# A change to a kernel

A Trainium2 kernel in raw Bass. Each change is traced through the code before it is run; then its result is given, and at the end why.

## The inputs

From the reference program:

~~~python
kernel_name = 'mk_flamingo_gated_d1_seqx_r2_4d1db9'
~~~

The reference program's inputs, by name, type and shape:

~~~text
x: float32 [8, 512, 512]
ctx_1024: float32 [8, 512, 512]
g_xattn: float32 [1]
g_ffn: float32 [1]
L0_xattn_Wq: float32 [512, 512]
L0_xattn_bq: float32 [512]
L0_xattn_Wk: float32 [512, 512]
L0_xattn_bk: float32 [512]
L0_xattn_Wv: float32 [512, 512]
L0_xattn_bv: float32 [512]
L0_xattn_Wo: float32 [512, 512]
L0_xattn_bo: float32 [512]
L0_ffn_Wr: float32 [512, 8]
L0_ffn_br: float32 [8]
L0_ffn_W1: float32 [8, 512, 2048]
L0_ffn_b1: float32 [8, 2048]
L0_ffn_W2: float32 [8, 2048, 512]
L0_ffn_b2: float32 [8, 512]
~~~

## The kernel

This version passes the check below. Parts that the changes do not touch are left out, as marked.

~~~python
import math
from contextlib import ExitStack
import concourse.bass as bass
from concourse import mybir
B, S, D = 8, 512, 512
H, HD = 16, 32
E, F = 8, 2048
N = B * S
CAP = math.ceil(1.2 * N / E)
P = 128
KT = D // P
NT = N // P
NG = H // 4
MT = F // P
C = -(-CAP // P)
CHUNK_ORDER = (C - 1,) + tuple(range(C - 1))
EPS = 1e-5
SX = 16.0
SW = 256.0
SQ = 16.0
SA = 64.0
f32, f16, bf16, i32 = mybir.dt.float32, mybir.dt.float16, mybir.dt.bfloat16, mybir.dt.int32
ALU = mybir.AluOpType
ACT = mybir.ActivationFunctionType
AX = mybir.AxisListType
VP = 5
# ... lines 27 to 34 stand in the diff
UNITS = 4 * NG
LAG_B, LAG_C = 6, 7
SLOTS = UNITS + LAG_C
LN_SLOT = 1
QK_FIRST, QK_SLOT = 4, (0, 1, 3, 4)
V_FIRST, V_SLOT = 2, (5, 6)
X2T_SLOT, PARTS_SLOT, LG_SLOT = 2, 4, 5
STORE_GROUP = 1
GROUP_END = [LAG_C + 4 * g + 3 for g in range(NG)]
PAIRS, PT_UNITS = 4, 5
SUMS = {10: (("pair", 0),), 12: (("pair", 1),), 14: (("pair", 2),), 16: (("pair", 3),), 17: (("unit", 8),),
        18: (("unit", 9), ("unit", 10)), 19: (("unit", 11),), 20: (("unit", 12), ("unit", 13)),
        21: (("unit", 14),), 22: (("unit", 15),)}
SUM_ORDER = [term for slot in sorted(SUMS) for term in SUMS[slot]]
SUM_COUNT = len(SUM_ORDER)
GROUP_SUMS = [[i for i, (kind, n) in enumerate(SUM_ORDER) if n // (2 if kind == "pair" else 4) == g] for g in range(NG)]
SUMS_END = [max(slot for slot in SUMS for term in SUMS[slot] if SUM_ORDER.index(term) in GROUP_SUMS[g]) for g in range(NG)]
GROUP_NORM = [16, 18, 20, 23]
GROUP_SPLIT = [17, 19, 21, 23]
X_NORM_SLOT = (5, 5, 6, 6)
def chunk_rows(c):
    return min(P, CAP - c * P)
def later_qk(s):
    return [QK_FIRST + j for j, slot in enumerate(QK_SLOT) if slot == s]
def sum_of_unit(u):
    return SUM_ORDER.index(("pair", u // 2) if u < 2 * PAIRS else ("unit", u))
def later_v(s):
    return [V_FIRST + j for j, slot in enumerate(V_SLOT) if slot == s]
# ... lines 63 to 65 left out
        self.before, self.per, self.at = [0] * 8, [0] * 8, {}
# ... lines 67 to 70 left out
        before, per, at = self.before, self.per, self.at
        self.before = [b + rounds * p for b, p in zip(before, per)]
# ... lines 73 to 77 left out
def layer_kernel(nc, x, ctx_in, g_x, g_f, Wq, bq, Wk, bk, Wv, bv, Wo, bo, Wr, br, W1, b1, W2, b2, out):
# ... lines 79 to 86 left out
    with stack:
        def sem(name):
            return stack.enter_context(nc.semaphore(name))
        def holder(es):
            return lambda name, shape, dt: es.enter_context(nc.sbuf_tensor(name, shape, dt))
        keep = holder(stack)
        ident = keep("ident", [P, P], f32)
# ... lines 94 to 102 left out
        psum = stack.enter_context(nc.psum_tensor("psum", [P, 8, 512], f32))
# ... lines 104 to 146 left out
        w1 = sb("w1", [P, 2, KT, F], f16)
        w2 = sb("w2", [P, 2, MT, D], f16)
        stage = sb("stage", [P, 2, F], f32)
        xg = sb("xg", [P, C, 2 * D], f16)
        xgT = sb("xgT", [P, 2 * KT, C * P], f16)
# ... lines 152 to 156 left out
        b1c = sb("b1c", [P, E, MT], f32)
        ident16 = sb("ident16", [P, P], f16)
        hot = sb("hot", [P, NT, P], bf16)
        iota_p = sb("iota_p", [P, P], bf16)
        slot_p = sb("slot_p", [P, E, NT], f32)
        c_of = sb("c_of", [P, E, NT], f32)
        parts = sb("parts", [P, E, NT, VP], bf16)
        c_row = sb("c_row", [P, C], f32)
        p_e = sb("p_e", [P, NT], f32)
        mask_e = sb("mask_e", [P, NT, C], bf16)
        val_e = sb("val_e", [P, NT, VW], bf16)
# ... lines 168 to 178 left out
        r = {n: free_rows[:, i * NT * E:(i + 1) * NT * E] for i, n in enumerate(names)}
        rs = {n: free_rows[:, len(names) * NT * E + i * NT:len(names) * NT * E + (i + 1) * NT]
              for i, n in enumerate("m1 z rz s1 m2 s2".split())}
        tile_no = sr("tile_no", [P, NT], f32)
        row_no = sr("row_no", [P, NT], f32)
# ... lines 184 to 199 left out
        hT = sb("hT", [P, 2, MT, CAP], f16)
# ... lines 201 to 251 left out
        def use(key, b):
            return use_last(key) if isinstance(b, int) and b == B - 1 else use_loop(key, b)
        def use_before(key, b):
            return use_last(key) if isinstance(b, int) and b == B else use_loop(key, b, back=1)
        bank_full = [sem(f"bank_full{i}") for i in range(8)]
        bank_read = [sem(f"bank_read{i}") for i in range(8)]
        def claim(pe, where, key, b=0):
            bank, n = where(key, b)
            if not (isinstance(n, int) and n == 0):
                pe.wait_ge(bank_read[bank], n)
            return psum[:, bank, :], bank_full[bank]
        def filled(eng, where, key, b=0):
            bank, n = where(key, b)
            eng.wait_ge(bank_full[bank], n + 1)
            return psum[:, bank, :], bank_read[bank]
        def read_by_last(where, key, b=0):
            bank, _ = where(key, b)
            return psum[:, bank, :], bank_read[bank]
# ... lines 270 to 300 left out
        r_in, r_consts, r_step, r_tanh, r_exp = (sem(n) for n in ("r_in", "r_consts", "r_step", "r_tanh", "r_exp"))
        bits_ready, masks_ready = sem("bits_ready"), sem("masks_ready")
        gT_full, cnt_ready, cnt_summed, next_ready, round_step = (
            sem(n) for n in ("gT_full", "cnt_ready", "cnt_summed", "next_ready", "round_step"))
# ... lines 305 to 309 left out
        chunk_hi = sem("chunk_hi")
        chunk_split = sem("chunk_split")
# ... lines 312 to 314 left out
        xg_in, xgT_full, xgT_read = sem("xg_in"), sem("xgT_full"), sem("xgT_read")
        xgT_in = sem("xgT_in")
        h_full, h_read, h_hi, h_ready = (sem(n) for n in ("h_full", "h_read", "h_hi", "h_ready"))
        y_full, b2_in, y_biased, y_ready, y_added = (sem(n) for n in ("y_full", "b2_in", "y_biased", "y_ready", "y_added"))
        block = stack.enter_context(nc.Block())
        PARTS = ((0, 0), (0, 1), (1, 0))
        ROWS = (("hi", "lo", "hi"), ("hi", "hi", "lo"))
        CHUNKS = ((0, 308), (308, CAP))
        def settle(eng):
            eng.sem_inc(settled, 1)
        def stack_heads(eng, b, i):
            which, m = QK_ORDER[i]
            n = "qk".index(which)
# ... lines 328 to 330 left out
            for rows, part in enumerate(ROWS[n]):
                src = qk_rows[n, m, ("hi", "lo").index(part)].rearrange("(j d) s -> d j s", j=4)
# ... lines 333 to 345 left out
        def bank16_rows(k):
            return psum[:, k, :].bitcast(f16).rearrange("p (i q) -> p i q", q=P)
        @block.sync
        def _(sp):
# ... lines 350 to 355 left out
            for n, v in enumerate((bq, bk, bv)):
# ... lines 357 to 384 left out
            def batch(b, first, last):
                if not last:
                    if first:
# ... lines 388 to 395 left out
                for g in range(NG):
                    sp.wait_ge(mrow_ready, NG * b + g + 1)
                    rows = stk[96:98, 0, 4 * g:4 * g + 4, :].rearrange("o h (t a q) -> o (h t) a q", t=KT, a=4)
                    for a in range(4):
                        sp.dma_start(rows[:, :, a, :], mrow[32 * a:32 * a + 32, g, :]).then_inc(mrow_in[g], 16)
                    if g == 0:
                        for i in range(QK_FIRST + 2, NQ):
                            stack_heads(sp, b, i)
                    if not last and g == NG - 1:
                        inputs_turned(b, 0)
                        inputs_turned(b, 1)
                    if g == STORE_GROUP:
                        if not first:
                            store_rows(b)
                            sp.wait_ge(x1_stored, 16 * KT * b)
                            sp.wait_ge(x2n_ready, KT * b)
                        settle(sp)
                        sp.dma_start(xres[:, :, :], x_b[b]).then_inc(xres_in, 16)
            batch(0, True, False)
            with sp.Fori(1, B - 1) as b:
                batch(b, False, False)
            batch(B - 1, False, True)
            store_rows(B)
            attention_over(sp)
            stores_over(sp)
# ... lines 421 to 427 stand in the diff
                for i in two:
                    chunk(8 * e + i, i, W1[e, i * P:(i + 1) * P, :], 1)
            def tokens_turned(n):
                sp.wait_ge(xg_in, 16 * C * n)
                settle(sp)
                sp.wait_ge(h_full, 2 * MT * n)
                settle(sp)
                for c in range(C):
                    sp.dma_start(xgT[:, :, c * P:(c + 1) * P], xg[:, c, :], transpose=True).then_inc(xgT_in, 16)
            for i in range(4):
                if i >= 2:
                    sp.wait_ge(chunk_in[i % 2], 16)
                sp.dma_start(first_stage(i), W1[0, i * P:(i + 1) * P, :]).then_inc(chunk_in[i % 2], 16)
            def expert(e, last):
                if isinstance(e, int) and e == 0:
                    for c in range(C):
                        sp.wait_ge(xg_first[c], 16)
                for i in range(4):
                    chunk(8 * e + 4 + i, i, W2[e, i * 4 * P:(i + 1) * 4 * P, :], 4)
                    if i == 1:
                        sp.wait_ge(y_biased, C * e)
                        sp.dma_start(b2b[:, :], b2[bass.ds(e, 1), :].to_broadcast((P, D))).then_inc(b2_in, 16)
                if not last:
                    w1_chunks(e + 1, (0, 1))
                    tokens_turned(e + 1)
# ... lines 453 to 458 left out
        def _(pool):
            g = nc.gpsimd
            g.memset(ident[:, :], 0.0).then_inc(ident_zero, 1)
# ... lines 462 to 465 left out
            g.affine_select(out=ident[:, :], in_=ident[:, :], compare_op=ALU.not_equal, fill=1.0, base=0,
# ... lines 467 to 482 left out
            g.tensor_copy(same_e[:, :].rearrange("p (t e) -> p t e", e=E),
                          expert_of[:, :].rearrange("p (o e) -> p o e", o=1).to_broadcast((P, NT // 2, E))).then_inc(masks_ready, 1)
            pool.wait_ge(masks_ready, 1)
            g.affine_select(out=rows_above[:, :].rearrange("p (t e) -> p t e", e=E),
                            in_=same_e[:, :].rearrange("p (t e) -> p t e", e=E), compare_op=ALU.is_gt, fill=0.0, base=0,
                            pattern=[[E, NT // 2], [0, E]], channel_multiplier=-1).then_inc(masks_ready, 1)
            def batch(b, first, last):
                heads_stacked(pool, b)
                for i, (which, m) in enumerate(QK_ORDER):
                    if i in (0, 2) and not first:
                        for tt in (i, i + 1):
                            inverse_deviation(1, tt, KT * b + (tt - KT))
                    n = "qk".index(which)
# ... lines 496 to 539 left out
            g.iota(tile_no[:, :], pattern=[[1, NT]], channel_multiplier=0, **iota).then_inc(r_consts, 1)
            g.iota(row_no[:, :], pattern=[[0, NT]], channel_multiplier=1, **iota).then_inc(r_consts, 1)
# ... lines 542 to 544 left out
            g.tensor_copy(ident16[:, :], ident[:, :]).then_inc(r_consts, 1)
            pool.wait_ge(r_consts, 9)
            for k, numbers in enumerate((tile_no, row_no)):
                g.tensor_copy(parts[:, :, :, k], numbers[:, :].rearrange("p (o t) -> p o t", o=1).to_broadcast(
                    (P, E, NT))).then_inc(r_consts, 1)
# ... lines 550 to 555 left out
            def gather(n):
                pool.wait_ge(tab_read, 2 * n + 2)
                if isinstance(n, int) and n == 1:
                    pool.wait_ge(xgT_full, C)
                elif not isinstance(n, int):
                    pool.wait_ge(xgT_in, 16 * C * n - 16 * C)
                settle(pool)
                for c in range(C):
                    landed = xg_first[c] if isinstance(n, int) and n == 0 else xg_in
# ... lines 565 to 568 left out
            def expert(e, last):
                if not last:
                    gather(e + 1)
                for i, c in enumerate(CHUNK_ORDER):
# ... lines 573 to 586 left out
        def _(act):
# ... lines 588 to 621 left out
            def batch(b, last):
                rows, parts, logits = router_copy(use, b, b)
                def queries_keys(i):
                    which, m = QK_ORDER[i]
                    n = "qk".index(which)
# ... lines 627 to 648 left out
                for t in range(SLOTS + 1):
# ... lines 650 to 661 left out
                    for hf in range(2):
                        if 0 <= u < UNITS:
# ... lines 664 to 670 left out
                            s.activation(pt_units[u % PT_UNITS][:, hf, :, :], psum[:, bank:bank + 2, :], ACT.Exp,
# ... lines 672 to 678 left out
                    if t in GROUP_END[:-1]:
                        gr = GROUP_END.index(t)
                        act.wait_ge(pv_done, UNITS * b + 4 * gr + 4)
                        act.wait_ge(norm_done, NG * b + max(gr - 1, 0))
                        s.activation(osum[:, gr % 2, 0, :], psum[:, 6, :], ACT.Copy).then_inc(osum_ready, 1)
                    if t in SUMS_END[:-1]:
                        gr = SUMS_END.index(t)
                        act.wait_ge(sums_done, SUM_COUNT * b + (GROUP_SUMS[gr][-1] + 1))
                        act.wait_ge(norm_done, NG * b + max(gr - 1, 0))
                        s.activation(osum[:, gr % 2, 1, :], psum[:, 7, :], ACT.Copy).then_inc(sums_ready, 1)
                    if last and t == GATING[0] + 1:
                        act.wait_ge(r_step, R_LOGITS)
                        s.activation(r["prob"][:, 0:T_LAST * E], r["d"][:, 0:T_LAST * E], ACT.Exp).then_inc(r_exp, 1)
                    if t in GROUP_SPLIT:
                        gr = GROUP_SPLIT.index(t)
# ... lines 694 to 703 left out
            for part, (t0, t1) in enumerate(LAST_PARTS):
# ... lines 705 to 711 left out
            act.wait_ge(r_step, R_GATES + R_LOGITS)
            s.activation(r["prob"][:, T_LAST * E:], r["d"][:, T_LAST * E:], ACT.Exp).then_inc(r_exp, 1)
            ps, read = filled(act, post, "b1")
            s.activation(b1c[:, :, :], ps[:, 0:P].rearrange("p (e m) -> p e m", e=E), ACT.Copy).then_inc(read, 1)
            def split_chunk(n, i, which):
                act.wait_ge(chunk_in[i % 2], 8 * n + 16 - 8 * (i % 2))
                dst = w1[:, 0, i, :] if which == 1 else w2[:, 0, 4 * i:4 * i + 4, :].rearrange("p k d -> p (k d)")
                s.activation(dst, stage[:, i % 2, :], ACT.Copy, scale=SW).then_inc(chunk_hi, 1)
            def first_hi(i):
                act.wait_ge(chunk_in[i % 2], 16 * (i // 2) + 16)
                s.activation(w1[:, 0, i, :], first_stage(i), ACT.Copy, scale=SW).then_inc(chunk_hi, 1)
            first_hi(0)
            first_hi(1)
            act.wait_ge(r_step, 2 * R_GATES)
            act.wait_ge(r_tanh, 1)
            gs = r["gs"][:, :].rearrange("p (t e) -> p e t", e=E)
            s.activation(r["gs"][:, :], r["g"][:, :], ACT.Copy, scale=tgf[:, 1:2]).then_inc(parts_ready, 1)
            for k in range(2, VP):
                if k == 2:
                    act.wait_ge(parts_ready, 1)
                else:
                    act.wait_ge(parts_left, k - 2)
                s.activation(parts[:, :, :, k], gs, ACT.Copy).then_inc(parts_ready, 1)
            first_hi(2)
            first_hi(3)
            copied(act, post, "b1")
            def expert(e, last):
# ... lines 739 to 745 stand in the diff
                    act.wait_ge(h_read, 2 * MT * e + 2 * m + 2)
                    s.activation(hT[:, 0, m, :], h32[:, m % 4, :], ACT.Copy).then_inc(h_hi, 1)
                    if m % 4 == 0:
                        act.wait_ge(y_full, C * e)
                        split_chunk(8 * e + 4 + m // 4, m // 4, 2)
                if not last:
                    for i in range(4):
                        split_chunk(8 * e + 8 + i, i, 1)
            expert(0, False)
            with act.Fori(1, E - 1) as e:
                expert(e, False)
            expert(E - 1, True)
        @block.vector
        def _(dve):
            v = nc.vector
            v.memset(wr[:, :, :], 0.0).then_inc(wr_zero, 1)
            dve.wait_ge(consts_ready, 4)
            v.reduce_sum(pick[:, :], ident[:, :].rearrange("p (k e) -> p e k", e=32)[:, 0:E, :], AX.X).then_inc(pick_ready, 1)
            def norm_stats(which, tt, n, src):
                v.bn_stats(stats[:, which, tt, :], src).then_inc(ln_stats[which], 1)
                dve.wait_ge(ln_stats[which], n + 1)
                settle(dve)
                v.bn_aggr(mv[:, which, tt, :], stats[:, which, tt, :]).then_inc(ln_mv[which], 1)
            def normalise(which, tt, n, src, dst, done):
                dve.wait_ge(ln_rstd[which], n + 1)
                v.tensor_scalar(dst, src, mv[:, which, tt, 0:1], rstd[:, which, tt:tt + 1],
                                ALU.subtract, ALU.mult).then_inc(done, 1)
            v.reduce_sum(expert_of[:, :], ident[:, :].rearrange("p (t e) -> p e t", e=E), AX.X).then_inc(pick_ready, 1)
            dve.wait_ge(consts_ready, 6)
            for i in range(ROUNDS):
                v.tensor_scalar(bits[:, i, :], col_no[:, :], BITS - 2 - 2 * i, None, ALU.logical_shift_left).then_inc(bits_ready, 1)
# ... lines 777 to 808 left out
            def scaled_logits(t0, t1, n):
                ts = slice(t0, t1)
                logits = lg[:, 1:, :].rearrange("p b (t e) -> p (b t) e", e=E)
                v.scalar_tensor_tensor(d[:, ts, :], logits[:, ts, :], 1.0 / SX, each_tile(brb[:, :], t0, t1), ALU.mult, ALU.add).then_inc(r_step, 1)
                dve.wait_ge(r_step, n + 1)
                v.reduce_max(m1[:, ts], d[:, ts, :], AX.X).then_inc(r_step, 1)
                dve.wait_ge(r_step, n + 2)
                v.tensor_tensor(d[:, ts, :], d[:, ts, :], over_e(m1, t0, t1), ALU.subtract).then_inc(r_step, 1)
                dve.wait_ge(r_step, n + 3)
                v.scalar_tensor_tensor(score[:, ts, :], d[:, ts, :], 0.0, each_tile(first8[:, :], t0, t1), ALU.is_ge, ALU.mult).then_inc(r_step, 1)
            def first_choice(t0, t1, n):
                ts = slice(t0, t1)
                dve.wait_ge(r_step, n + 4)
                v.reduce_max(s1[:, ts], score[:, ts, :], AX.X).then_inc(r_step, 1)
                dve.wait_ge(r_step, n + 5)
                v.tensor_tensor(hot1[:, ts, :], score[:, ts, :], over_e(s1, t0, t1), ALU.is_equal).then_inc(r_step, 1)
                dve.wait_ge(r_exp, 1 if n == 0 else 2)
                v.reduce_sum(z[:, ts], prob[:, ts, :], AX.X).then_inc(r_step, 1)
                dve.wait_ge(r_step, n + 6)
                v.scalar_tensor_tensor(d[:, ts, :], hot1[:, ts, :], -FLOOR, d[:, ts, :], ALU.mult, ALU.add).then_inc(r_step, 1)
                dve.wait_ge(r_step, n + 7)
                v.reciprocal(rz[:, ts], z[:, ts]).then_inc(r_step, 1)
            def second_choice(t0, t1, n):
                ts = slice(t0, t1)
                dve.wait_ge(r_step, n + 8)
                v.reduce_max(m2[:, ts], d[:, ts, :], AX.X).then_inc(r_step, 1)
                dve.wait_ge(r_step, n + 9)
                v.tensor_tensor(prob[:, ts, :], prob[:, ts, :], over_e(rz, t0, t1), ALU.mult).then_inc(r_step, 1)
                dve.wait_ge(r_step, n + 10)
                v.tensor_tensor(d[:, ts, :], d[:, ts, :], over_e(m2, t0, t1), ALU.subtract).then_inc(r_step, 1)
                dve.wait_ge(r_step, n + 12)
                v.scalar_tensor_tensor(score[:, ts, :], d[:, ts, :], 0.0, each_tile(first8[:, :], t0, t1), ALU.is_ge, ALU.mult).then_inc(r_step, 1)
            def chosen_gates(t0, t1, n):
                ts = slice(t0, t1)
                dve.wait_ge(r_step, n + 13)
                v.reduce_max(s2[:, ts], score[:, ts, :], AX.X).then_inc(r_step, 1)
                dve.wait_ge(r_step, n + 14)
                v.tensor_tensor(hot2[:, ts, :], score[:, ts, :], over_e(s2, t0, t1), ALU.is_equal).then_inc(r_step, 1)
                dve.wait_ge(r_step, n + 15)
                v.tensor_tensor(hot1[:, ts, :], hot1[:, ts, :], hot2[:, ts, :], ALU.add).then_inc(r_step, 1)
                dve.wait_ge(r_step, n + R_GATES - 1)
                v.tensor_tensor(gate[:, ts, :], prob[:, ts, :], hot1[:, ts, :], ALU.mult).then_inc(r_step, 1)
            def batch(b, last):
# ... lines 852 to 856 left out
                def inverse_sums(g):
# ... lines 858 to 860 left out
                    else:
                        dve.wait_ge(sums_done, SUM_COUNT * b + SUM_COUNT)
                        dve.wait_ge(norm_done, NG * b + g)
                        sums = psum[:, 7, :]
                    v.transpose(turned_sums[:, :], sums).then_inc(sums_turned, 1)
                    dve.wait_ge(sums_turned, NG * b + g + 1)
                    own = mx[:, NT // 2 * g:NT // 2 * g + NT // 2]
# ... lines 868 to 870 left out
                    v.transpose(osum[:, g % 2, 1, :].rearrange("p (c k) -> p c k", k=32),
                                own.rearrange("p (c o) -> p c o", o=1).to_broadcast((P, NT // 2, 32))).then_inc(rinv_done, 1)
# ... lines 873 to 877 left out
                for t in range(SLOTS + 1):
# ... lines 879 to 909 left out
                    if t in GROUP_NORM:
                        g = GROUP_NORM.index(t)
# ... lines 912 to 916 left out
                        v.tensor_tensor(t32[:, :], osum[:, g % 2, 0, :] if g < NG - 1 else psum[:, 6, :], osum[:, g % 2, 1, :],
# ... lines 918 to 950 left out
            v.reduce_sum(group[:, :], ident[:, :].rearrange("p (j r) -> p r j", r=VW), AX.X).then_inc(select_ready, 1)
            scaled_logits(T_LAST, NT, R_GATES)
# ... lines 953 to 955 left out
            first_choice(T_LAST, NT, R_GATES)
            second_choice(T_LAST, NT, R_GATES)
            chosen_gates(T_LAST, NT, R_GATES)
            gates_T = psum[:, 2, 0:2 * P]
            dve.wait_ge(r_consts, R_CONSTS)
            dve.wait_ge(bits_ready, ROUNDS)
            dve.wait_ge(gT_full, 2)
            for i in range(ROUNDS):
# ... lines 964 to 977 left out
                v.scalar_tensor_tensor(chosen[:, :, 0:n], psum[:, 1, 0:4].rearrange("p (k o) -> p k o", o=1).to_broadcast((P, 4, n)),
# ... lines 979 to 983 left out
            for kind, compare in enumerate((ALU.is_gt, ALU.is_equal)):
                for half in range(2):
                    j = 2 * kind + half
                    with nc.allow_low_precision(reason="counts up to P, exact in bfloat16"):
                        v.tensor_scalar(marks[:, j, 1:P + 1], gates_T[:, half * P:(half + 1) * P], tau[:, :], None, compare,
                                        ALU.add, accum_out=totals[:, j:j + 1]).then_inc(marks_ready, 1)
            dve.wait_ge(rows_summed, 1)
            v.tensor_tensor(marks[:, :, 0:1], psum[:, 3, 0:4].rearrange("p (j o) -> p j o", o=1),
                            first_kept[:, :].rearrange("p (j o) -> p j o", o=1), ALU.add).then_inc(kept_step, 1)
            v.tensor_scalar(room[:, :], psum[:, 3, 4:5], -1.0, float(CAP), ALU.mult, ALU.add).then_inc(kept_step, 1)
# ... lines 994 to 1005 left out
            pos_e = by_expert(psum[:, 2, 0:NT * E])
# ... lines 1007 to 1013 left out
            def take_expert(n):
                dve.wait_ge(tab_summed, n)
                v.tensor_copy(p_e[:, :], slot_p[:, n, :]).then_inc(val_ready, 1)
                v.tensor_tensor(mask_e[:, :, :], c_of[:, n, :].rearrange("p (t o) -> p t o", o=1).to_broadcast((P, NT, C)),
                                c_row[:, :].rearrange("p (o c) -> p o c", o=1).to_broadcast((P, NT, C)),
                                ALU.is_equal).then_inc(val_ready, 1)
                dve.wait_ge(val_ready, 3 * n + 2)
                v.tensor_tensor(val_e[:, :, 0:VP * C].rearrange("p t (k c) -> p t k c", c=C),
                                mask_e[:, :, :].rearrange("p t (o c) -> p t o c", o=1).to_broadcast((P, NT, VP, C)),
                                parts[:, n, :, :].rearrange("p t (k o) -> p t k o", o=1).to_broadcast((P, NT, VP, C)),
                                ALU.mult).then_inc(val_ready, 1)
            def hot_rows(t):
                v.tensor_scalar(hot[:, t, :], iota_p[:, :], p_e[:, t:t + 1], None, ALU.is_equal).then_inc(hot_ready, 1)
            def copy_table(n):
                dve.wait_ge(tab_summed, n + 1)
                dve.wait_ge(tab_full, n)
                v.tensor_copy(by_tile[:, :], psum[:, 5, 0:P]).then_inc(tab_copied, 1)
            def read_table(n):
                dve.wait_ge(tab_full, n + 1)
                dve.wait_ge(idx_kept, 2 * n)
                if not (isinstance(n, int) and n < 2):
                    dve.wait_ge(xg_in, 16 * C * n - 16 * C)
                v.tensor_copy(idx_new[:, :], psum[:, 5, 256:256 + C]).then_inc(tab_read, 1)
                v.tensor_copy(gate_new[:, :], psum[:, 5, 256 + C:256 + 2 * C]).then_inc(tab_read, 1)
            def split_quarter(n, i, q, which):
                if q == 0:
                    dve.wait_ge(chunk_hi, n + 1)
                cols = slice(q * F // 4, (q + 1) * F // 4)
# ... lines 1042 to 1049 stand in the diff
            def copy_chunk(c):
                dve.wait_ge(xgT_full, c + 1)
                v.tensor_copy(xgT[:, :, c * P:(c + 1) * P], bank16_rows(6 + c % 2)).then_inc(xgT_read, 1)
            dve.wait_ge(parts_ready, VP - 1)
            take_expert(0)
            for t in range(NT):
                hot_rows(t)
# ... lines 1057 to 1089 stand in the diff
                dve.wait_ge(idx_kept, 2 * e + 2)
                for i, c in enumerate(CHUNK_ORDER):
                    rows = chunk_rows(c)
                    if more >= 1 and i < 4:
                        for q in range(4):
                            split_quarter(8 * e + 8 + i, i, q, 1)
                    dve.wait_ge(y_full, C * e + i + 1)
                    dve.wait_ge(y_ready, C * e + i)
                    v.scalar_tensor_tensor(y32[0:rows, :], psum[0:rows, Y_BANK[i], :], 1.0 / SW, b2b[0:rows, :],
                                           ALU.mult, ALU.add).then_inc(y_biased, 1)
                    dve.wait_ge(y_biased, C * e + i + 1)
                    v.tensor_scalar(y[0:rows, c, :], y32[0:rows, :], gate_now[0:rows, c:c + 1], None, ALU.mult).then_inc(y_ready, 1)
            expert(0, 2)
            with dve.Fori(1, E - 2) as e:
                expert(e, 2)
            expert(E - 2, 1)
            expert(E - 1, 0)
        @block.tensor
        def _(pe):
            t_ = nc.tensor
            def product(dst, pairs):
                for i, (lhsT, rhs) in enumerate(pairs):
                    last = t_.matmul(dst, lhsT, rhs, start=(i == 0), stop=(i == len(pairs) - 1))
                return last
            def transposes(dst, srcs):
                for i, src in enumerate(srcs):
                    last = t_.transpose(dst[:, i * P:(i + 1) * P], src, ident[:, :])
# ... lines 1117 to 1121 left out
            t_.transpose(dst[:, 0:12], bias_rows[:, :], ident[0:12, 0:12]).then_inc(full, 1)
# ... lines 1123 to 1139 left out
            def router(where, b, n):
# ... lines 1141 to 1145 left out
                def parts():
# ... lines 1147 to 1150 left out
                    for kt in range(KT):
                        last = t_.matmul(dst[32 * kt:32 * kt + 32, :], wr[:, kt, :], x2nT[:, kt, :], start=True, stop=True)
                    last.then_inc(full, 1)
                def logits():
                    copied(pe, where, "lg_parts", b)
                    dst, full = claim(pe, where, "lg", b)
                    for tt in range(KT):
                        last = t_.matmul(dst[:, tt * E:(tt + 1) * E], lg_parts[:, tt * P:(tt + 1) * P], pick[:, :],
# ... lines 1159 to 1161 left out
            def batch(b, last_batch, first=False):
                rows, parts, logits = router(use, b, KT * b)
                def queries_keys(i, halves=range(2)):
                    which, m = QK_ORDER[i]
                    n = "qk".index(which)
                    if m == 0 and first:
                        for kt in range(KT):
                            copied(pe, pre, ("actT", n, kt))
                    if m == 0 and not first:
# ... lines 1171 to 1174 left out
                    for kt in [2 * half + j for half in halves for j in range(2)]:
                        for wp, xp in PARTS:
                            last = t_.matmul(psum[:, bank, :], wT[:, n, wp, kt, m * P:(m + 1) * P], actT[:, n, xp, kt, :],
                                             start=(kt == 0 and (wp, xp) == (0, 0)),
                                             stop=(kt == KT - 1 and (wp, xp) == (1, 0)))
                    if 1 in halves:
                        last.then_inc(bank_full[bank], 1)
                def scores(s, qt):
                    if s < UNITS:
                        dst, full = claim(pe, use, ("S", s, qt), b)
                        t_.matmul(dst, stk[0:96, 0, s, qt * P:(qt + 1) * P], stk[0:96, 1, s, :],
                                  start=True, stop=True).then_inc(full, 1)
                def less_maxima(u, hf):
                    if 0 <= u < UNITS:
                        g, kt = u // 4, u % 4
                        _, full = claim(pe, use, ("ST", u, hf), b)
                        for j in range(2):
                            h = 4 * g + 2 * hf + j
                            last = t_.matmul(psum[:, 2 + 2 * hf + j, :], stk[0:98, 1, h, kt * P:(kt + 1) * P],
                                             stk[0:98, 0, h, :], start=True, stop=True)
                        last.then_inc(full, 1)
                def with_values(u):
                    if 0 <= u < UNITS:
                        g, kt = u // 4, u % 4
                        for j in range(4):
                            h = 4 * g + j
                            last = t_.matmul(psum[32 * j:32 * j + 32, 6, :], v32[:, kt, HD * h:HD * h + HD],
                                             pt_units[u % PT_UNITS][:, j // 2, j % 2, :], start=(kt == 0), stop=(kt == KT - 1))
                        last.then_inc(pv_done, 1)
                def with_ones(s):
                    for kind, n in SUMS.get(s, ()):
                        i = SUM_ORDER.index((kind, n))
                        terms = next(t for t in GROUP_SUMS if i in t)
                        gr = GROUP_SUMS.index(terms)
# ... lines 1209 to 1213 left out
                        for j in range(4):
                            last = t_.matmul(psum[32 * j:32 * j + 32, 7, :], ones32[:, :], src[:, j // 2, j % 2, :],
                                             start=(i == terms[0]), stop=(i == terms[-1]))
                        last.then_inc(sums_done, 1)
                def values(tt, halves=range(2)):
# ... lines 1219 to 1221 left out
                    for kt in [2 * half + j for half in halves for j in range(2)]:
                        for xp, wp in PARTS:
                            last = t_.matmul(psum[:, bank, :], actT[:, 1, xp, kt, tt * P:(tt + 1) * P], wT[:, 2, wp, kt, :],
                                             start=(kt == 0 and (xp, wp) == (0, 0)),
                                             stop=(kt == KT - 1 and (xp, wp) == (1, 0)))
                    if 1 in halves:
                        last.then_inc(bank_full[bank], 1)
                def filling(s, half):
                    for i in later_qk(s):
                        queries_keys(i, (half,))
                    if s == X2T_SLOT:
                        rows((2 * half, 2 * half + 1))
                    if (s, half) == (PARTS_SLOT, 1):
                        parts()
                    for tt in later_v(s):
                        values(tt, (half,))
                    if (s, half) == (LG_SLOT, 1):
# ... lines 1239 to 1243 left out
                if first:
# ... lines 1245 to 1280 left out
                for gs in (range(KT - 1), range(KT - 1, KT)):
                    for tt in range(KT):
# ... lines 1283 to 1285 left out
                        for kt in gs:
                            if tt == 0:
                                pe.wait_ge(a_ready, NG * b + kt + 1)
                            for ap, wp in PARTS:
                                last = t_.matmul(psum[:, bank, :], aT[:, ap, kt, tt * P:(tt + 1) * P], wT[:, 3, wp, kt, :],
                                                 start=(kt == 0 and (ap, wp) == (0, 0)),
                                                 stop=(kt == KT - 1 and (ap, wp) == (1, 0)))
                        if gs[0] == KT - 1:
                            last.then_inc(bank_full[bank], 1)
            batch(0, False, True)
            with pe.Fori(1, B - 1) as b:
                batch(b, False)
            batch(B - 1, True)
            def keep_clock(times):
                for _ in range(times):
                    t_.matmul(psum[:, 7, :], wT[:, 0, 0, 0, 0:P], wT[:, 0, 0, 0, :], start=True, stop=True)
            keep_clock(14)
            for tt in range(KT):
                pe.wait_ge(x2n_ready, KT * (B - 1) + tt + 1)
                dst, full = claim(pe, post, ("x2T", tt))
                transposes(dst, [x2n[:, tt, kt * P:(kt + 1) * P] for kt in range(KT)]).then_inc(full, 1)
                keep_clock((6, 1, 2, 0)[tt])
            dst_lg, lg_full = claim(pe, post, "lg")
            for part, (t0, t1) in enumerate(LAST_PARTS):
                copied(pe, post, ("x2T", t1 - 1))
                dst, full = claim(pe, post, ("lg_parts", part))
                for kt in range(KT):
                    last = t_.matmul(dst[32 * kt:32 * kt + 32, 0:(t1 - t0) * P], wr[:, kt, :], x2nT[:, kt, t0 * P:t1 * P],
                                     start=True, stop=True)
                last.then_inc(full, 1)
            for part, (t0, t1) in enumerate(LAST_PARTS):
                copied(pe, post, ("lg_parts", part))
                for tt in range(t0, t1):
# ... lines 1319 to 1330 stand in the diff
                pe.wait_ge(cnt_ready, 3 * i + 3)
                t_.matmul(psum[:, 1, 0:4], same_e[:, :], cnt[:, :], start=True, stop=True).then_inc(cnt_summed, 1)
            pe.wait_ge(marks_ready, 4)
            t_.matmul(psum[:, 3, 0:4:2], rows_above[:, :], totals[:, 0:4:2], start=True, stop=True)
            t_.matmul(psum[:, 3, 1:4:2], rows_above[:, :], totals[:, 1:4:2], start=True, stop=False)
            t_.matmul(psum[:, 3, 1:4:2], same_e[:, :], totals[:, 0:4:2], start=False, stop=True)
            t_.matmul(psum[:, 3, 4:5], same_e[:, :], totals[:, 0:1], start=True, stop=False)
            t_.matmul(psum[:, 3, 4:5], same_e[:, :], totals[:, 1:2], start=False, stop=True).then_inc(rows_summed, 1)
            pe.wait_ge(kept_step, 6)
            for half in range(2):
                t_.transpose(psum[:, 2, half * P:(half + 1) * P], pos[:, half, :], ident[:, :]).then_inc(pos_full, 1)
            def table(n):
                pe.wait_ge(val_ready, 3 * n + 3)
                if not (isinstance(n, int) and n == 0):
                    pe.wait_ge(y_biased, C * n - C)
                for t in range(NT):
                    j = t % 4
                    if j == 0:
                        pe.wait_ge(hot_ready, NT * n + t + 4)
                    mm = t_.matmul(psum[32 * j:32 * j + 32, 5, 0:P], val_e[:, t, :], hot[:, t, :],
                                   start=(t < 4), stop=(t >= NT - 4))
                mm.then_inc(tab_summed, 1)
            def select_slots(n):
                pe.wait_ge(tab_copied, n + 1)
                t_.matmul(psum[:, 5, 256:256 + 2 * C], by_tile[:, :], select[:, :], start=True, stop=True).then_inc(tab_full, 1)
            table(0)
            pe.wait_ge(select_ready, 3)
            select_slots(0)
# ... lines 1359 to 1399 stand in the diff
                    if i == 0:
                        pe.wait_ge(y_biased, C * e)
                    elif i == 1:
                        if not last:
                            pe.wait_ge(tab_read, 2 * e + 4)
                    else:
                        pe.wait_ge(y_biased, C * e + i - 1)
                    for k in range(MT):
                        if i == 0:
                            pe.wait_ge(h_ready, MT * e + k + 1)
                            pe.wait_ge(chunk_split, 4 * (8 * e + 4) + k + 1)
                        for hp, wp in PARTS:
                            mm = t_.matmul(psum[0:rows, Y_BANK[i], :], hT[:, hp, k, c * P:c * P + rows], w2[:, wp, k, :],
                                           start=(k == 0 and (hp, wp) == (0, 0)), stop=(k == MT - 1 and (hp, wp) == (1, 0)))
                    mm.then_inc(y_full, 1)
            expert(0, False)
            with pe.Fori(1, E - 1) as e:
                expert(e, False)
            expert(E - 1, True)
BITS = 30
WHOLE = 1.5 * 2 ** 23
ROUNDS = BITS // 2
FAR = 1024
FLOOR = 3.0e38
R_CONSTS = 13
R_LOGITS = 3
R_GATES = 17
# ... lines 1427 to 1444 left out
~~~

## The check

Each version is built for the chip and then run in the instruction-level simulator with its race detector on. The run must end, and the outputs must be finite and agree with the reference within bounds. A version can fail by a data race, a semaphore race, a deadlock, NaN or inf, wrong values, a read of memory that it has not written, or a refusal by the build. The simulator fills memory that was never written with NaN and refuses most reads of bytes that still belong to an earlier tile.

## Change 1, to the kernel above

~~~diff
--- before.py
+++ after.py
@@ -27,8 +27,12 @@
 LAST_PARTS = ((0, 2), (2, 4))
 VW = 32
 TABLE_M, SELECT_M, TAKE_M = 4, 6, 8
+FIRST_HOT_M, FIRST_TABLE_M, FIRST_SELECT_M, FIRST_TAKE_M = 4, 10, 12, 12
 T_LAST = NT - KT
 GATING = (17, 19, 21, 22)
+FIRST_FREE = (13, 14)
+FIRST_LOWS = {0: ((0, 2), (1, 2)), 1: ((2, 2), (3, 2)), 2: ((0, 3), (1, 3)), 3: ((2, 3), (3, 3))}
+FIRST_H = ((0, 0), (1, 0), (0, 1), (1, 1))
 Y_BANK = (4, 5, 4, 5, 4)
 NQ = 8
 QK_ORDER = [("q", 0), ("k", 0), ("q", 1), ("k", 1), ("q", 2), ("k", 2), ("q", 3), ("k", 3)]
@@ -421,7 +425,7 @@
             sp.dma_start(b1_rows[:, :], b1.rearrange("e (m p) -> (e m) p", p=P)).then_inc(b1_in, 16)
             def chunk(n, i, src, parts):
                 if not (isinstance(n, int) and n < 2):
-                    sp.wait_ge(chunk_split, 4 * n - 4)
+                    sp.wait_ge(chunk_split, FIRST_FREE[n - 4] if isinstance(n, int) and n < 6 else 4 * n - 4)
                 dst = stage[:, i % 2, :].rearrange("p (k d) -> p k d", k=parts)
                 sp.dma_start(dst, src.rearrange("(k p) d -> p k d", p=P)).then_inc(chunk_in[i % 2], 16)
             def w1_chunks(e, two):
@@ -739,7 +743,8 @@
                 for m in range(MT):
                     act.wait_ge(h_ready, MT * e + max(m - 3, 0))
                     for ch, (c0, c1) in enumerate(CHUNKS):
-                        act.wait_ge(h_full, 2 * MT * e + 2 * m + ch + 1)
+                        order = FIRST_H.index((m, ch)) if isinstance(e, int) and e == 0 and m < 2 else 2 * m + ch
+                        act.wait_ge(h_full, 2 * MT * e + order + 1)
                         settle(act)
                         s.activation(h32[:, m % 4, c0:c1], psum[:, (2 * m + ch) % 4, 0:c1 - c0], ACT.Silu,
                                      scale=1.0 / (SX * SW), bias=b1c[:, e, m:m + 1]).then_inc(h_read, 1)
@@ -1042,8 +1047,7 @@
                 part = [w1[:, j, i, cols] if which == 1 else w2[:, j, 4 * i + q, :] for j in range(2)]
                 v.scalar_tensor_tensor(part[1], stage[:, i % 2, cols], SW, part[0], ALU.mult, ALU.subtract).then_inc(chunk_split, 1)
             def first_lo(i, q):
-                if q == 0:
-                    dve.wait_ge(chunk_hi, i + 1)
+                dve.wait_ge(chunk_hi, i + 1)
                 cols = slice(q * F // 4, (q + 1) * F // 4)
                 v.scalar_tensor_tensor(w1[:, 1, i, cols], first_stage(i)[:, cols], SW, w1[:, 0, i, cols],
                                        ALU.mult, ALU.subtract).then_inc(chunk_split, 1)
@@ -1057,33 +1061,42 @@
             copy_table(0)
             read_table(0)
             for i in range(4):
-                for q in range(4):
-                    first_lo(i, q)
-                    if i >= 2 and q % 2 == 1:
-                        copy_chunk(2 * (i - 2) + q // 2)
-            copy_chunk(C - 1)
-            take_expert(1)
-            for t in range(NT):
-                hot_rows(t)
+                first_lo(i, 0)
+            for c in range(C):
+                copy_chunk(c)
+            for i in range(4):
+                first_lo(i, 1)
             def expert(e, more):
+                first = isinstance(e, int) and e == 0
+                table_m = FIRST_TABLE_M if first else TABLE_M
+                select_m = FIRST_SELECT_M if first else SELECT_M
+                take_m, rows_m = (FIRST_TAKE_M, 8) if first else (TAKE_M, 4)
                 for m in range(MT):
                     dve.wait_ge(h_hi, MT * e + m + 1)
                     v.tensor_tensor(hT[:, 1, m, :], h32[:, m % 4, :], hT[:, 0, m, :], ALU.subtract).then_inc(h_ready, 1)
+                    if first:
+                        for i, q in FIRST_LOWS.get(m, ()):
+                            first_lo(i, q)
                     if m >= 1:
                         split_quarter(8 * e + 4 + (m - 1) // 4, (m - 1) // 4, (m - 1) % 4, 2)
+                    if first and FIRST_HOT_M <= m < FIRST_HOT_M + 4:
+                        if m == FIRST_HOT_M:
+                            take_expert(1)
+                        for t in range((m - FIRST_HOT_M) * 8, (m - FIRST_HOT_M) * 8 + 8):
+                            hot_rows(t)
                     if m == TABLE_M:
                         dve.wait_ge(y_added, 16 * C * e)
                         dve.wait_ge(tab_read, 2 * e + 2)
                         v.tensor_copy(idx_now[:, :], idx_new[:, :]).then_inc(idx_kept, 1)
                         v.tensor_copy(gate_now[:, :], gate_new[:, :]).then_inc(idx_kept, 1)
-                    if m == TABLE_M + 1 and more >= 1:
+                    if m == table_m + 1 and more >= 1:
                         copy_table(e + 1)
-                    if m == SELECT_M + 1 and more >= 1:
+                    if m == select_m + 1 and more >= 1:
                         read_table(e + 1)
-                    if m >= TAKE_M and more >= 2:
-                        if m == TAKE_M:
+                    if m >= take_m and more >= 2:
+                        if m == take_m:
                             take_expert(e + 2)
-                        for t in range((m - TAKE_M) * 4, (m - TAKE_M) * 4 + 4):
+                        for t in range((m - take_m) * rows_m, (m - take_m) * rows_m + rows_m):
                             hot_rows(t)
                 split_quarter(8 * e + 4 + 3, 3, 3, 2)
                 dve.wait_ge(b2_in, 16 * e + 16)
@@ -1319,12 +1332,12 @@
                     last = t_.matmul(dst_lg[:, tt * E:(tt + 1) * E], lg_parts[:, tt * P:(tt + 1) * P], pick[:, :],
                                      start=True, stop=True)
             last.then_inc(lg_full, 1)
+            pe.wait_ge(r_step, 2 * R_GATES)
+            for half in range(2):
+                t_.transpose(psum[:, 2, half * P:(half + 1) * P], r["g"][:, half * P:(half + 1) * P], ident[:, :]).then_inc(gT_full, 1)
             pe.wait_ge(b1_in, 16)
             dst, full = claim(pe, post, "b1")
             t_.transpose(dst[:, 0:P], b1_rows[:, :], ident[:, :]).then_inc(full, 1)
-            pe.wait_ge(r_step, 2 * R_GATES)
-            for half in range(2):
-                t_.transpose(psum[:, 2, half * P:(half + 1) * P], r["g"][:, half * P:(half + 1) * P], ident[:, :]).then_inc(gT_full, 1)
             pe.wait_ge(masks_ready, 2)
             pe.wait_ge(r_consts, R_CONSTS)
             for i in range(ROUNDS):
@@ -1359,41 +1372,53 @@
             def keep_busy(times):
                 for _ in range(times):
                     t_.matmul(psum[:, 4, :], w1[:, 0, 0, 0:P], w1[:, 0, 0, 0:512], start=True, stop=True)
-            pe.wait_ge(chunk_hi, 1)
-            keep_busy(8)
-            for c in range(C):
+            def turn_chunk(c):
                 pe.wait_ge(xg_first[c], 16)
                 if c >= 2:
                     pe.wait_ge(xgT_read, c - 1)
                 for i in range(2 * KT):
                     last = t_.transpose(bank16_rows(6 + c % 2)[:, i, :], xg[:, c, i * P:(i + 1) * P], ident16[:, :])
                 last.then_inc(xgT_full, 1)
-                keep_busy(2)
+            def hidden(e, m, chs, lows):
+                for kt in range(KT):
+                    if lows:
+                        pe.wait_ge(chunk_split, m + kt + 1 if isinstance(e, int) and e == 0 else 4 * (8 * e + kt + 1))
+                    for wp, xp in PARTS:
+                        for ch in chs:
+                            c0, c1 = CHUNKS[ch]
+                            mm = t_.matmul(psum[:, (2 * m + ch) % 4, 0:c1 - c0], w1[:, wp, kt, m * P:(m + 1) * P],
+                                           xgT[:, KT * xp + kt, c0:c1], start=(kt == 0 and (wp, xp) == (0, 0)),
+                                           stop=(kt == KT - 1 and (wp, xp) == (1, 0)))
+                            if kt == KT - 1 and (wp, xp) == (1, 0):
+                                mm.then_inc(h_full, 1)
+            pe.wait_ge(chunk_hi, 1)
+            keep_busy(8)
+            for c in range(3):
+                turn_chunk(c)
+                if c < 2:
+                    keep_busy(2)
+            pe.wait_ge(xgT_read, 3)
+            hidden(0, 0, (0,), True)
+            for c in range(3, C):
+                turn_chunk(c)
+            hidden(0, 1, (0,), False)
+            pe.wait_ge(xgT_read, C)
+            for m in range(2):
+                hidden(0, m, (1,), False)
             def expert(e, last):
-                for m in range(MT):
+                first = isinstance(e, int) and e == 0
+                for m in range(2 if first else 0, MT):
                     if m == 0:
-                        if isinstance(e, int) and e == 0:
-                            pe.wait_ge(xgT_read, C)
-                        else:
-                            pe.wait_ge(xgT_in, 16 * C * e)
+                        pe.wait_ge(xgT_in, 16 * C * e)
                     for ch in range(2):
                         if m >= 2:
                             pe.wait_ge(h_read, 2 * MT * e + 2 * m + ch - 3)
                         else:
                             pe.wait_ge(h_read, 2 * MT * e)
-                    for kt in range(KT):
-                        if m == 0:
-                            pe.wait_ge(chunk_split, 4 * (8 * e + kt + 1))
-                        for wp, xp in PARTS:
-                            for ch, (c0, c1) in enumerate(CHUNKS):
-                                mm = t_.matmul(psum[:, (2 * m + ch) % 4, 0:c1 - c0], w1[:, wp, kt, m * P:(m + 1) * P],
-                                               xgT[:, KT * xp + kt, c0:c1], start=(kt == 0 and (wp, xp) == (0, 0)),
-                                               stop=(kt == KT - 1 and (wp, xp) == (1, 0)))
-                                if kt == KT - 1 and (wp, xp) == (1, 0):
-                                    mm.then_inc(h_full, 1)
-                    if not last and m == TABLE_M:
+                    hidden(e, m, (0, 1), m == 0 or (first and m % 4 == 0))
+                    if not last and m == (FIRST_TABLE_M if first else TABLE_M):
                         table(e + 1)
-                    if not last and m == SELECT_M:
+                    if not last and m == (FIRST_SELECT_M if first else SELECT_M):
                         select_slots(e + 1)
                 for i, c in enumerate(CHUNK_ORDER):
                     rows = chunk_rows(c)
~~~

### Trace

**Step 1. Hunks in order.**
1. Constants: new `FIRST_*` tables. `FIRST_FREE = (13, 14)`, `FIRST_LOWS` spreads quarters 2 and 3 of the first W1 splits over m = 0..3, and `FIRST_H` reorders the first hidden pieces.
2. SP `chunk`: for n = 4 and 5 the `chunk_split` wait becomes 13 and 14 instead of 12 and 16. Touches `stage`, `chunk_in`.
3. ACT `expert`: the `h_full` count follows `FIRST_H` for e = 0, m < 2. PSUM banks 0..3.
4. DVE `first_lo`: waits on `chunk_hi` for every quarter.
5. DVE prologue and `expert`: the order of `first_lo`, `copy_chunk`, `take_expert(1)` and `hot_rows` changes. Touches `w1`, `xgT`, `hot`, `val_e`, `chunk_split`, `xgT_read`, `hot_ready`.
6. PE: the gate transposes into bank 2 move above the `b1` transpose.
7. PE: `turn_chunk` and `hidden` are factored out. The first hidden piece runs between chunk turns, and table and select steps for expert 0 come later.

**Step 2. Sizes.** CAP = ceil(614.4) = 615, C = 5, MT = 16, KT = 4. A quarter of F is 512 columns, which is four values of m. The chunks are columns 0..307 and 308..614.

**Step 3. ACT order for e = 0.** PE fills (0,0), (1,0), (0,1), (1,1). `FIRST_H.index((0,1))` is 2, so ACT waits for `h_full` 3. For (1,0) it waits for 2, already met, and for (1,1) it waits for 4. From m = 2 the count is 2m + ch + 1 and PE issues (2,0) as its fifth piece. The counts agree.

**Step 4. Are the xgT columns ready for the early pieces?** `hidden(0, 0, (0,), True)` reads columns 0..307, inside chunks 0..2, and follows `pe.wait_ge(xgT_read, 3)`. The ch = 1 pieces follow `pe.wait_ge(xgT_read, C)`. Turning chunk 3 waits for `xgT_read` 2 (bank 7 was last chunk 1) and chunk 4 waits for 3 (bank 6 was chunk 2). Closed by those waits.

**Step 5. DVE counts on `chunk_split`.** Printed incrementers are `first_lo` and `split_quarter`. In the prologue, `first_lo(i, 0)` gives 1..4 and `first_lo(i, 1)` gives 5..8. PE at m = 0 waits kt + 1 = 1..4, and at m = 4 it waits 5..8; both match.

In `expert(0, 2)`, m = 0 adds (0,2) and (1,2), giving 10. Next, m = 1 adds (2,2) and (3,2), giving 12, then `split_quarter(4, 0, 0, 2)` gives 13. At m = 2 come 14, 15 and a split at 16; at m = 3 come 17, 18 and a split at 19.

PE at m = 8 waits 9..12, which matches. At m = 12 it waits 13..16, while the wanted quarters land at 14, 15, 17 and 18. Does PE read `w1` too early there? PE at m = 12 also waits for `h_read` 21, from ACT at m = 10, which first waited for `h_ready` 7. That increment is DVE's m = 6 subtraction, queued after `first_lo(3, 3)`. VectorE is a strict FIFO in the Trainium skill's advanced details, so this reading is covered, although the count itself is wrong.

**Step 6. Who reaches 13 for SP?** The same interleaving matters to the new SP wait:
`sp.wait_ge(chunk_split, FIRST_FREE[n - 4] if isinstance(n, int) and n < 6 else 4 * n - 4)`.
SP handles expert 0 with e as an integer, as its test `isinstance(e, int) and e == 0` shows. The first call is `chunk(8 * e + 4 + i, i, W2...)` with i = 0, so n = 4 and SP waits for 13 before it issues the W2 DMA that increments `chunk_in[0]`.

Increments of `chunk_in[0]` so far are first-stage i = 0 and i = 2, together 32.

ACT in `expert(0)` at m = 0: two SiLU pieces, `h_read` 2, then `h_hi` 1, then, as m % 4 == 0, `act.wait_ge(y_full, 0)` and `split_chunk(4, 0, 2)`. That waits for `chunk_in[0]` at 8·4 + 16 − 0 = 48. Only SP's chunk 4 takes it from 32 to 48. ACT's queue is in order, so ACT stands there.

DVE at m = 0 waits `h_hi` 1, subtracts, and runs `first_lo(0, 2)` and `first_lo(1, 2)`: `chunk_split` is 10. At m = 1 it begins with `dve.wait_ge(h_hi, MT * e + m + 1)`, which is 2. The second `h_hi` is issued by ACT at m = 1, behind the blocked `split_chunk`.

So SP waits for 13, DVE has posted 10 and waits for ACT, and ACT waits for SP. The ring is closed.

**Step 7. Can anything else break the ring?** Could another instruction post `chunk_split`? The only printed increments are in the two DVE functions, and DVE is blocked. Could `h_hi` reach 2 otherwise? Its one printed increment is the hT copy in ACT's loop.

Even if `h_hi` were met, m = 1 would bring the count only to 12. The thirteenth increment is then `split_quarter(4, 0, 0, 2)`, which first does `dve.wait_ge(chunk_hi, n + 1)` = 5. `chunk_hi` is 4 after the four `first_hi`, and the fifth is the same blocked `split_chunk(4, ...)`. The ring closes a second time.

Before the change all sixteen `first_lo` came ahead of `expert`, so 12 was reached without ACT's m = 0 split; the new order took that away.

**Step 8. PE during the stall.** PE at m = 2 needs `h_read` 1 and 2, present; at m = 3 it needs 3 and stops, as ACT never starts m = 1. Nothing on PE feeds the ring.

**Step 9. Remaining places.** The gate transposes keep `pe.wait_ge(r_step, 2 * R_GATES)` in front. The claim on the `b1` bank now comes after them, and the lines that place `b1` are left out, so its bank is not judged.

`take_expert(1)` sits at m = 4 behind `tab_summed` 1, met in the prologue. For expert 0, `take_expert(2)` at m = 12 waits for `tab_summed` 2, and PE's `table(1)` is at m = 10; `copy_table(1)` is at m = 11 and `read_table(1)` at m = 13 after `select_slots(1)` at m = 12. Hot rows: 8 per m over four m is 32 = NT in both passes. None of this is reached.

`first_lo(3, 0)` waits for `chunk_hi` 4, and ACT's `first_hi(3)` comes ahead of its expert loop. The four first-stage DMAs wait only for earlier DMAs, not for splits, so the DVE prologue does not stall on SP's chunk 4.

**Step 10. Weighing.** The ring of Step 6 depends on no timing: SP needs 13, and only 10 can be posted before DVE needs ACT, which needs SP's DMA. It occurs on every schedule, in the first trip of expert 0. The doubtful `chunk_split` count at m = 12 lies beyond that point and is covered anyway. No certain race, illegal operand or unwritten read was found before the stall. The forecast is a run that stops with SP, ACT and DVE waiting on each other.

Verdict before the run: it deadlocks (chance of passing: 3 in 100).

### Result

The version deadlocked.

~~~text
DeadlockException: Deadlock detected!
simulate(): machine quiescent with 18 timeline(s) still parked — deadlock:
  core 0 I-1220: parked on SemWait { wait: SyncWait { sync_type: semaphore, id: 223, ant_name: Some("tab_read"), wait_mode: sem_ge_imm, wait_value: Some(4), wait_reg: None }, receive_overhead_ns: 8 }
  core 0 I-2232: parked on SemWait { wait: SyncWait { sync_type: semaphore, id: 213, ant_name: Some("chunk_in0"), wait_mode: sem_ge_imm, wait_value: Some(48), wait_reg: None }, receive_overhead_ns: 8 }
  core 0 I-4329: parked on SemWait { wait: SyncWait { sync_type: semaphore, id: 231, ant_name: Some("h_hi"), wait_mode: sem_ge_imm, wait_value: Some(2), wait_reg: None }, receive_overhead_ns: 7 }
[cut]
~~~

## Trying a fix

Step 6 found this ring. Of the 18 parked timelines the cut message prints three: `chunk_in0` below 48 is ACT's `split_chunk(4, 0, 2)`, `h_hi` below 2 is DVE at m = 1, and `tab_read` below 4 is Pool's later gather. The thirteenth `chunk_split` must be posted at m = 0.

~~~diff
--- before.py
+++ after.py
@@ -32,5 +32,5 @@
 GATING = (17, 19, 21, 22)
 FIRST_FREE = (13, 14)
-FIRST_LOWS = {0: ((0, 2), (1, 2)), 1: ((2, 2), (3, 2)), 2: ((0, 3), (1, 3)), 3: ((2, 3), (3, 3))}
+FIRST_LOWS = {0: ((0, 2), (1, 2), (2, 2), (3, 2), (0, 3), (1, 3)), 1: ((2, 3), (3, 3))}
 FIRST_H = ((0, 0), (1, 0), (0, 1), (1, 1))
 Y_BANK = (4, 5, 4, 5, 4)
~~~

At m = 0 DVE now posts 9 to 14, so SP passes 13 and 14 before DVE needs `h_hi` 2 or `chunk_hi` 5. At m = 1 it posts 15 and 16 ahead of the W2 split at 17, so PE's counts at m = 8, m = 12 and for W2 are exact. The risk is `first_stage`, left out: 13 and 14 free `stage` only if it holds first chunks 0 and 1, which is likely. The unseen `b1` bank is a second risk. Chance of passing: 75 in 100.

The patched version passed the check.

The run confirms that posting six quarters at m = 0 cures the ring, with the counts 13 to 16 now exact; it was not run on a chip. The later spread over m = 2 and 3 is given up. The try's "must be posted at m = 0" names the latest place while the rest of the code stands; the prologue would do too. Moving ACT's first W2 split later would not open the ring by itself: DVE's `split_quarter(4, 0, 0, 2)` at m = 1 would still wait for `chunk_hi` 5 from that split, with only 12 posted. That `stage` holds first chunks 0 and 1 was a guess at left-out lines; the pass fits it.

## Why change 1 failed

The rule that decides the case is in the code: an increment that a wait needs must not be queued behind an instruction that itself depends on that wait. The queues are in order and the waits are in the program itself, so a chip would hang too. Before the change the prologue posted all sixteen `first_lo` increments ahead of DVE's first `h_hi` wait, and chunks 4 and 5 asked for 12 and 16.

The old 13 was also miscounted in the failing version: with the `split_quarter` at m = 1 included, (0, 3) would have landed at 14 and (1, 3) at 15.

The trace in hindsight. The forecast of a deadlock was right, and Step 6 decided it; Step 7 holds too. Step 5 cites the wrong page: the Trainium skill states VectorE's strict FIFO on its TensorE and PSUM pages, not in the advanced details. Step 5's doubt about PE at m = 12 was real as a miscount but lay past the stall; in the patched version those quarters land at 13 to 16, so the count is exact. Step 6 took 13 as given and did not ask whether it was late enough to free the stage. Step 9 left the `b1` bank unjudged; the patched version keeps that move and passed, though no run tested that hunk alone.

To carry over. When a change moves semaphore increments of a prologue into a loop, recount each waiter's constant with every increment interleaved there, and check that no wait on the way to that count depends on the waiter itself.
